# Prologue of the attention kernel reordered: batch 0 stacking split per projection tile, transpose and job banks reassigned, output-weight split moved earlier

A Trainium2 kernel in raw Bass, reviewed for correctness before it was run.

## The reference

~~~python
import numpy as np
import jax
import jax.numpy as jnp
def _softmax(x, axis=-1):
    return jax.nn.softmax(x, axis=axis)
def _gelu(x):
    return jax.nn.gelu(x, approximate=True)
def _silu(x):
    return jax.nn.silu(x)
def _sigmoid(x):
    return jax.nn.sigmoid(x)
def _layernorm(x, axis=-1, eps=1e-05):
    m = jnp.mean(x, axis=axis, keepdims=True)
    v = jnp.var(x, axis=axis, keepdims=True)
    return (x - m) / jnp.sqrt(v + eps)
def _scatter_add(tgt, idx, src, axis=0):
    return tgt.at[idx].add(src)
def _segment_sum(src, seg, n):
    return jax.ops.segment_sum(src, seg, n)
kernel_name = 'mk_adj_preln_d1_adj_r2_d31cf9'
def setup_inputs(seed: int=0):
    np.random.seed(seed)
    _w = jnp.asarray
    def _rec_inputs():
        import jax
        import jax.numpy as jnp
        _gk = jax.random.key(seed)
        x = 7.22e-05 + 1 * jax.random.normal(jax.random.fold_in(_gk, 1), (32, 256, 512), jnp.float32)
        _w = (1.0 + jnp.arange(256, dtype=jnp.float32)) ** (-0.5)
        _w = _w / _w.mean()
        _pij = jnp.clip(0.03125 * _w[:, None] * _w[None, :], 0.0, 1.0)
        _a = jax.random.uniform(jax.random.fold_in(_gk, 2), (32, 256, 256)) < _pij
        _a = jnp.logical_or(_a, jnp.swapaxes(_a, -1, -2))
        _a = jnp.logical_or(_a, jnp.eye(256, dtype=bool))
        _af = _a.astype(jnp.float32)
        _af = _af * jax.random.uniform(jax.random.fold_in(_gk, 3), (32, 256, 256), jnp.float32, 0.05, 4.42607)
        adj = _af
        return (x, adj)
    x, adj = _rec_inputs()
    def _L0_gnn_setup():
        import jax, jax.numpy as jnp
        import numpy as np
        NUM_HEADS = 16
        key = jax.random.key(seed)
        ks = jax.random.split(key, 7)
        B, N, D = (16, 256, 512)
        return {'x': jax.random.normal(ks[0], (B, N, D), dtype=jnp.float32), 'spatial_encoding': jax.random.normal(ks[1], (B, N, N), dtype=jnp.float32), 'edge_encoding': jax.random.normal(ks[2], (B, N, N), dtype=jnp.float32), 'Wq': jax.random.normal(ks[3], (D, D), dtype=jnp.float32) * D ** (-0.5), 'Wk': jax.random.normal(ks[4], (D, D), dtype=jnp.float32) * D ** (-0.5), 'Wv': jax.random.normal(ks[5], (D, D), dtype=jnp.float32) * D ** (-0.5), 'Wo': jax.random.normal(ks[6], (D, D), dtype=jnp.float32) * D ** (-0.5)}
    _L0_gnn_all = _L0_gnn_setup()
    _L0_gnn_in = {k: v for k, v in _L0_gnn_all.items() if k in ('Wq', 'Wk', 'Wv', 'Wo')}
    del _L0_gnn_all
    return {'x': x, 'adj': adj, 'L0_gnn_Wq': _L0_gnn_in['Wq'], 'L0_gnn_Wk': _L0_gnn_in['Wk'], 'L0_gnn_Wv': _L0_gnn_in['Wv'], 'L0_gnn_Wo': _L0_gnn_in['Wo']}
def reference(x, adj, L0_gnn_Wq, L0_gnn_Wk, L0_gnn_Wv, L0_gnn_Wo):
    import jax
    import jax.numpy as jnp
    def _L0_gnn_ref(x, spatial_encoding, edge_encoding, Wq, Wk, Wv, Wo):
        import jax, jax.numpy as jnp
        import numpy as np
        NUM_HEADS = 16
        B, N, D = x.shape
        H = NUM_HEADS
        hd = D // H
        scale = D ** (-0.5)
        def split_heads(t):
            return t.reshape(B, N, H, hd).transpose(0, 2, 1, 3)
        q = split_heads(x @ Wq.T)
        k = split_heads(x @ Wk.T)
        v = split_heads(x @ Wv.T)
        bias = (spatial_encoding + edge_encoding)[:, None]
        a = jnp.einsum('bhnd,bhmd->bhnm', q, k) * scale + bias
        row_nonzero = jnp.any(a != 0, axis=-1, keepdims=True)
        a = jnp.where(row_nonzero, a, -jnp.inf)
        p = jax.nn.softmax(a, axis=-1)
        p = jnp.where(jnp.isnan(p), 0.0, p)
        o = jnp.einsum('bhnm,bhmd->bhnd', p, v)
        o = o.transpose(0, 2, 1, 3).reshape(B, N, D)
        return o @ Wo.T
    h = jnp.maximum(_layernorm(x, axis=-1), 0.0)
    x = x + _L0_gnn_ref(h, adj, adj, L0_gnn_Wq, L0_gnn_Wk, L0_gnn_Wv, L0_gnn_Wo)
    return x
_drawn_inputs = setup_inputs
def setup_inputs(seed=0):
    import zlib
    import numpy as np
    out = dict(_drawn_inputs(seed))
    spreads = {}
    factors = {'L0_gnn_Wq': 2.92, 'L0_gnn_Wk': 2.868}
    for name, (base, spread) in spreads.items():
        noise = np.random.default_rng([zlib.crc32(name.encode()), seed]).standard_normal(out[name].shape)
        drawn = base * np.exp(spread * noise) if base else spread * noise
        out[name] = jnp.asarray(drawn.astype(out[name].dtype))
    for name, factor in factors.items():
        out[name] = (out[name] * factor).astype(out[name].dtype)
    return out
~~~

## The kernel before

This version passed the check below.

Parts that the change does not touch are left out, as marked.

~~~python
from contextlib import ExitStack
import concourse.bass as bass
from concourse import mybir
ALU = mybir.AluOpType
ACT = mybir.ActivationFunctionType
AX_X = mybir.AxisListType.X
F32 = mybir.dt.float32
F32R = mybir.dt.float32r
F16 = mybir.dt.float16
I32 = mybir.dt.int32
P = 128
HEADS = 16
EPS = 1e-5
GREATEST = 3.4e38
EXPONENT = 0x7F800000
LEAST_SCALE = 2.0 ** -100
W_TOP, SUM_TOP, H_TOP = 2.0 ** 14, 2.0 ** 15, 2.0 ** 9
PRODUCTS = {"qk": 24, "v": 12, "y": 12, "h": 4, "o": 4}
JOBS = {
    0: [("qk", 3, 0, 0, 12)],
    1: [("qk", 3, 0, 12, 24), ("v", 2, 0, 0, 2)],
    2: [("v", 2, 0, 2, 12), ("v", 3, 0, 0, 3)],
    3: [("v", 3, 0, 3, 12), ("o", 1, -1, 0, 4)],
    4: [("h", 0, 1, 0, 4), ("y", 0, -1, 0, 6)],
    5: [("y", 0, -1, 6, 9), ("h", 1, 1, 0, 4), ("y", 0, -1, 9, 12)],
    6: [("qk", 0, 1, 0, 12)],
    7: [("qk", 0, 1, 12, 24)],
    8: [("qk", 1, 1, 0, 12)],
    9: [("qk", 1, 1, 12, 24)],
    10: [("qk", 2, 1, 0, 12)],
    11: [("qk", 2, 1, 12, 24)],
    12: [("y", 1, -1, 0, 6)],
    13: [("y", 1, -1, 6, 12), ("o", 0, 0, 0, 4)],
    14: [("v", 0, 1, 0, 12)],
    15: [("v", 1, 1, 0, 12)],
}
ORDER = [j[:2] for hh in range(HEADS) for j in JOBS[hh] if j[3] == 0]
BANK = {job: i % 2 for i, job in enumerate(ORDER)}
PER_BATCH = {"h": 2, "qk": 4, "v": 4, "o": 2, "y": 2}
AHEAD = 3
SCORE_BANK = [hh % 3 for hh in range(HEADS - 1)] + [1]
def bank_before(hh):
    return next(n for n in range(1, HEADS) if SCORE_BANK[hh - n] == SCORE_BANK[hh])
def jobs_at(hh, first, last):
    return [j for j in JOBS[hh] if not (first and j[2] < 0) and not (last and j[2] > 0)]
def ended_before(hh, first, last):
    if hh:
        return [j[:3] for j in jobs_at(hh - 1, first, last)
                if j[4] == PRODUCTS[j[0]]]
    return [(kind, n, d - 1) for kind, n, d, _, end in JOBS[HEADS - 1]
            if end == PRODUCTS[kind] and not (first and d < 1)]
def attention_block(nc, x, adj, wq, wk, wv, wo_t, out):
    B, N, D = x.shape
    NT = N // P
    KT = D // P
    HD = D // HEADS
    G = P // HD
    HALF = D // 2
    HH = HEADS // 2
    VW = 2 * HD + 2
    ONES, LOW = HD, HD + 1
    FREE = 3 * HD
    PAIRS = HEADS // 2
    UNTOP = 1.0 / (W_TOP * H_TOP)
    V_UNTOP = 1.0 / (2.0 * SUM_TOP)
    HALF_SCALE = 0.5 * float(D) ** -0.5
    STACKED = 16 * 3
# ... lines 68 to 71 left out
    with ExitStack() as ctx:
        def sb(name, shape, dt=F32):
            return ctx.enter_context(nc.sbuf_tensor(name, shape, dt))
        def psum(name):
            return ctx.enter_context(nc.psum_tensor(name, [P, 512], F32))
        def sem(name):
            return ctx.enter_context(nc.semaphore(name))
        WQ, WK, WV = range(3)
# ... lines 80 to 83 left out
        TURNS = [(WQ, 0), (WK, 0), (WQ, 1), (WK, 1), (WV, 0), (WV, 1)]
        SUMMED = [(WQ, 1), (WV, 0), (WV, 1)]
# ... lines 86 to 97 left out
        BOUND = N // 4
# ... lines 99 to 110 left out
        EXTENT, SCALE, UNSCALE = range(3)
# ... lines 112 to 117 left out
        minus_half = sb("minus_half", [P, NT])
        rstd = sb("rstd", [P, NT])
        ident = sb("ident", [P, P])
        s_ps = [psum(f"s_ps{i}") for i in range(3)]
        pT_ps = [psum(f"pT_ps{i}") for i in range(2)]
        o_ps = psum("o_ps")
        o_sums = o_ps[:, :].rearrange("p (q c) -> p q c", c=P)
        job_ps = [psum(f"job_ps{i}") for i in range(2)] + [s_ps[0]]
        turn_ps = [pT_ps, s_ps[0:2], [s_ps[2], o_ps]]
        w_loaded = [[sem(f"w_loaded{i}_{half}") for half in range(2)] for i in range(3)]
        wo_loaded = [sem(f"wo_loaded{half}") for half in range(2)]
        w_extent, w_sum, w_scales = sem("w_extent"), sem("w_sum"), sem("w_scales")
        w_clamped, w_floored = sem("w_clamped"), sem("w_floored")
        first_scaled, w_scaled, w_turned = sem("first_scaled"), sem("w_scaled"), sem("w_turned")
        w_high, w_split = sem("w_high"), sem("w_split")
        q_scales = sem("q_scales")
        wo_high, wo_split = sem("wo_high"), sem("wo_split")
        ident_zero, constants = sem("ident_zero"), sem("constants")
        x_loaded, adj_loaded, res_loaded = sem("x_loaded"), sem("adj_loaded"), sem("res_loaded")
# ... lines 137 to 154 left out
        last_added, last_o, last_ended, last_y = sem("last_added"), sem("last_o"), sem("last_ended"), sem("last_y")
        stored = [sem(f"stored{i}") for i in range(NT)]
        went_on = {e: sem(f"went_on_{e}") for e in ("dve", "pool", "sp")}
        block = ctx.enter_context(nc.Block())
        def settled(engine, name):
            engine.sem_inc(went_on[name], 1)
        def weight_waits(engine, i, half):
            engine.wait_ge(w_split, TURNS.index((i, half)) + 1)
        def bank(kind, n, b):
            if isinstance(b, int) and (kind, n, b) == ("h", 1, 0):
                return 1 - BANK[kind, n]
            return BANK[kind, n]
        def count(kind, n, b):
            return b * PER_BATCH[kind] + (n + 1)
        def head_no(b, hh):
            return b * HEADS + hh
        def stack_count(half, b):
            return b * (2 * STACKED) + STACKED * (half + 1)
        @block.sync
        def _(sp):
            def stack(half, b, first):
                sp.wait_ge(taken["qk"], count("qk", 2 * half + 1, b))
                settled(sp, "sp")
                if not first:
                    sp.wait_ge(scores_ready, head_no(b, 0) + (HH * (half + 1) - HEADS))
                    settled(sp, "sp")
                for j in range(G):
                    for r, pair in enumerate((slice(1, 3), slice(0, 3, 2), slice(1, 4, 2))):
                        sp.dma_start(qk_stack[HD * r:HD * (r + 1), half, j, :, :, :].bitcast(F32),
                                     qk_parts[HD * j:HD * (j + 1), half, pair, :, :].bitcast(F32)
                                     ).then_inc(stacked[j], 16)
            def load_tokens(b):
                sp.wait_ge(h_ready, b)
                settled(sp, "sp")
                sp.dma_start(x_in[:, :, :], x_d[b]).then_inc(x_loaded, 16)
            sp.dma_start(x_in[:, :, :], x_d[0]).then_inc(x_loaded, 16)
            w_d = [w.rearrange("(c p) k -> p c k", p=P) for w in (wq, wk, wv)]
            for i, half in TURNS:
                sp.dma_start(w_in[i][:, 2 * half:2 * half + 2, :], w_d[i][:, 2 * half:2 * half + 2, :]
                             ).then_inc(w_loaded[i][half], 16)
            sp.dma_start(adj_in[:, :, :], adj_d[0]).then_inc(adj_loaded, 16)
            for half in range(2):
                sp.dma_start(wo_in[half][:, :, :],
                             wo_t.rearrange("(k p) n -> p k n", p=P)[:, 2 * half:2 * half + 2, :]
                             ).then_inc(wo_loaded[half], 16)
            sp.dma_start(x_res[:, :, :], x_d[0]).then_inc(res_loaded, 16)
            load_tokens(1)
            stack(0, 0, True)
            def body(b, first, last):
                if not last:
                    sp.wait_ge(adj_copied, b + 1)
                    settled(sp, "sp")
                    sp.dma_start(adj_in[:, :, :], adj_d[b + 1]).then_inc(adj_loaded, 16)
                stack(1, b, first)
                if not (last or isinstance(b, int) and b + 2 == B):
                    load_tokens(b + 2)
                if not first:
                    store(b - 1, 0)
                if not last:
                    stack(0, b + 1, False)
                if not first:
                    store(b - 1, 1)
                    sp.dma_start(x_res[:, :, :], x_d[b]).then_inc(res_loaded, 16)
            def store(b, t):
                sp.wait_ge(y_ready, b * NT + (t + 1))
                settled(sp, "sp")
                sp.dma_start(out_d[b, :, t, :], y[:, t, :]).then_inc(stored[t], 16)
            body(0, True, False)
            with sp.Fori(1, B - 2) as b:
# ... lines 224 to 226 left out
            for t in range(NT):
                sp.wait_ge(last_y, t + 1)
                sp.dma_start(out_d[B - 1, :, t, :], y[:, t, :]).then_inc(stored[t], 16)
            for t in range(NT):
                sp.wait_ge(stored[t], 16 * B)
        @block.tensor
        def _(pe):
            last_in = {}
            def begin(kind, n, d, b):
                i = bank(kind, n, b + d)
                if i in last_in:
                    was, m, e = last_in[i]
                    pe.wait_ge(taken[was], count(was, m, b + e))
                last_in[i] = (kind, n, d)
            def product(dst, lhs, rhs, start, stop):
# ... lines 242 to 247 left out
            oT = (oT_hi, oT_lo)
            def job(kind, n, d, start, stop, b):
                ps = job_ps[bank(kind, n, b + d)]
                if start == 0:
# ... lines 252 to 258 left out
                elif kind == "qk":
                    half = PRODUCTS["qk"] // 2
                    if n == 0 and start == 0:
                        pe.wait_ge(taken["h"], count("h", 0, b + d))
                    if n == 0 and start <= half // 2 < stop:
                        pe.wait_ge(taken["h"], count("h", 1, b + d))
                    for i, w in enumerate((WQ, WK)):
                        if start < (i + 1) * half and stop > i * half:
# ... lines 267 to 274 left out
                elif kind == "o":
                    if start == 0:
                        pe.wait_ge(o_ready, (b + d) * PAIRS + 4 * (n + 1))
                    for k, t in [divmod(i, NT) for i in range(start, stop)]:
                        end = nc.tensor.transpose(ps[:, k * N + t * P:k * N + (t + 1) * P],
                                                  o[:, t, (2 * n + k) * P:(2 * n + k + 1) * P], ident[:, :])
                else:
                    half = PRODUCTS["y"] // 2
                    if n == 0 and start == 0:
                        pe.wait_ge(taken["o"], count("o", 0, b + d))
                    if n == 0 and start <= half < stop:
                        pe.wait_ge(taken["o"], count("o", 1, b + d))
                    end = product(ps[:, :], [lambda k, v=v: v[:, k, n * P:(n + 1) * P] for v in oT],
                                  [lambda k, w=w: w[:, k, :] for w in (wo_hi, wo_lo)], start, stop)
                if stop == PRODUCTS[kind]:
                    end.then_inc(ended[kind], 1)
            def scores(b, hh, early=False):
                if hh % HH < G:
                    pe.wait_ge(stacked[hh % G], stack_count(hh // HH, b))
                if not early:
                    pe.wait_ge(shifted, head_no(b, hh) + (1 - bank_before(hh)))
                stack = qk_stack[:, hh // HH, hh % G, :, hh % HH // G, :]
                for t in range(NT):
                    end = nc.tensor.matmul(s_ps[SCORE_BANK[hh]][:, t * N:(t + 1) * N], stack[:, 0, t * P:(t + 1) * P],
                                           stack[:, 1, :], start=True, stop=True)
                end.then_inc(scores_ready, 1)
            def transpose_probs(b, hh, early):
# ... lines 302 to 304 left out
                for m in range(NT):
                    for t in range(NT):
                        end = nc.tensor.transpose(pT_ps[hh % 2][:, m * N + t * P:m * N + (t + 1) * P],
                                                  probs[hh % 2][:, t, m * P:(m + 1) * P], ident[:, :])
                end.then_inc(pT_ready, 1)
            def values(b, hh, early):
                if hh % HH == 0:
                    pe.wait_ge(taken["v"], count("v", 2 * (hh // HH) + 1, b))
                if hh % 2 == 0 and not early:
                    pe.wait_ge(factor_ready, b * PAIRS + hh // 2)
                pe.wait_ge(pT_split, head_no(b, hh) + 1)
                for t in range(NT):
                    q = (hh % 2) * NT + t
                    ps = o_ps[:, q * P:(q + 1) * P]
                    for m in range(NT):
                        hi = pT_hi[hh % 4][:, m, t * P:(t + 1) * P]
                        lo = pT_lo[hh % 4][:, m, t * P:(t + 1) * P]
                        v = v_parts[:, m, hh, :]
                        nc.tensor.matmul(ps[:, 0:LOW + HD], hi, v[:, 0:LOW + HD], start=m == 0, stop=False)
                        end = nc.tensor.matmul(ps[:, 0:HD + 1], lo, v[:, 0:HD + 1], start=False, stop=m == NT - 1)
                end.then_inc(pv_done, 1)
            def turn(i, half):
                at = TURNS.index((i, half))
                if at == 0:
                    pe.wait_ge(first_scaled, 1)
                else:
                    pe.wait_ge(w_scaled, at)
                if at >= 3:
                    pe.wait_ge(w_split, at - 2)
                for k in range(KT):
                    for t in range(2):
                        col = (k % 2) * HALF + t * P
                        end = nc.tensor.transpose(turn_ps[at % 3][k // 2][:, col:col + P],
                                                  w_in[i][:, 2 * half + t, k * P:(k + 1) * P], ident[:, :])
                end.then_inc(w_turned, 1)
            pe.wait_ge(constants, 3)
            turn(WQ, 0)
            for n in range(2):
                job("h", n, 0, 0, 4, 0)
            turn(WK, 0)
            weight_waits(pe, WQ, 0)
            job("qk", 0, 0, 0, 12, 0)
            weight_waits(pe, WK, 0)
            job("qk", 0, 0, 12, 24, 0)
            job("qk", 1, 0, 0, 24, 0)
            turn(WQ, 1)
            turn(WK, 1)
            turn(WV, 0)
            turn(WV, 1)
            weight_waits(pe, WV, 0)
            scores(0, 0, True)
            job("v", 0, 0, 0, 12, 0)
            scores(0, 1, True)
            job("qk", 2, 0, 0, 24, 0)
            job("v", 1, 0, 0, 12, 0)
            weight_waits(pe, WV, 1)
            scores(0, 2, True)
            def body(b, first, last):
                for hh in range(HEADS):
                    transpose_probs(b, hh, first and hh < 2)
                    if hh + AHEAD < HEADS:
                        scores(b, hh + AHEAD)
                    elif not last:
                        scores(b + 1, hh + AHEAD - HEADS)
                    for was in range(hh - 2, hh) if hh % 2 == 0 else ():
                        if was >= 0:
                            values(b, was, first and was < 2)
                        elif not first:
                            values(b - 1, HEADS + was, False)
                    for kind, n, d, start, stop in jobs_at(hh, first, last):
                        job(kind, n, d, start, stop, b)
                for i, (kind, n, d) in last_in.items():
                    last_in[i] = (kind, n, d - 1)
# ... lines 378 to 392 left out
            def last_product(n, start, stop):
                if start == 0:
                    begin("y", n, -1, B)
                    pe.wait_ge(taken["o"], count("o", 0, B - 1))
                elif start == 6:
                    pe.wait_ge(last_taken, 1)
# ... lines 399 to 415 left out
        def _(act):
# ... lines 417 to 422 left out
            def sum_weight(i, half):
                spare = [y[:, k, :] for k in range(2)] if i == WQ else [
                    minus[half][:, k, :, :].rearrange("p t n -> p (t n)") for k in range(2)]
                act.wait_ge(w_loaded[i][half], 16)
                for k in range(2):
                    at = 2 * half + k
                    end = nc.scalar.activation(spare[k], w_in[i][:, at, :], ACT.Abs,
                                               accum_out=w_scale[:, i, EXTENT, at:at + 1])
                end.then_inc(w_sum, 1)
            def high_weight(i, half):
                at = TURNS.index((i, half))
                act.wait_ge(w_turned, at + 1)
                for j in range(2):
                    end = nc.scalar.activation(w_hi[i][:, 2 * j:2 * j + 2, half * HALF:(half + 1) * HALF],
                                               turn_ps[at % 3][j][:, :].rearrange("p (k n) -> p k n", k=2), ACT.Copy)
                end.then_inc(w_high, 1)
            def high_out_weight(half):
                act.wait_ge(o_scaled, half + 1)
                nc.scalar.activation(wo_hi[:, 2 * half:2 * half + 2, :], wo_in[half][:, :, :],
                                     ACT.Copy).then_inc(wo_high, 1)
            def take(kind, n, b, early=False):
                ps = job_ps[bank(kind, n, b)]
                if kind == "y" and not (isinstance(b, int) and b == 0):
                    act.wait_ge(stored[n], b * 16)
                act.wait_ge(ended[kind], count(kind, n, b))
                if kind == "h":
                    nc.scalar.activation(hT_hi[:, 2 * n:2 * n + 2, :], ps[:, :].rearrange("p (k n) -> p k n", k=2),
                                         ACT.Relu).then_inc(high["h"], 1)
                elif kind == "qk":
                    nc.scalar.activation(qk_parts[:, n // 2, 1, n % 2, :], ps[:, 0:N], ACT.Copy,
                                         scale=q_scale[:, n:n + 1])
                    nc.scalar.activation(qk_parts[:, n // 2, 2, n % 2, :], ps[:, N:2 * N], ACT.Copy,
                                         scale=UNTOP).then_inc(high["qk"], 1)
                elif kind == "v":
                    t, half = n % NT, n // NT
                    if not early:
                        act.wait_ge(pv_done, head_no(b, 0) + (HH * (half + 1) - HEADS))
                    nc.scalar.activation(v_parts[:, t, half * HH:(half + 1) * HH, 0:HD],
                                         ps[:, 0:HALF].rearrange("p (h d) -> p h d", d=HD), ACT.Copy,
                                         scale=V_UNTOP).then_inc(high["v"], 1)
                elif kind == "o":
                    nc.scalar.activation(oT_hi[:, 2 * n:2 * n + 2, :], ps[:, :].rearrange("p (k n) -> p k n", k=2),
                                         ACT.Copy).then_inc(high["o"], 1)
                else:
                    nc.scalar.activation(y[:, n, :], ps[:, :], ACT.Copy).then_inc(taken["y"], 1)
            def copy_outputs(b, pair, early):
                act.wait_ge(pv_done, head_no(b, 2 * pair + 2))
                if not early:
                    act.wait_ge(o_ready, b * PAIRS + (pair - 1))
                nc.scalar.activation(o_raw[pair % 2][:, :, :],
                                     o_ps[:, :].rearrange("p (q c) -> p q c", c=P)[:, :, 0:LOW + HD],
                                     ACT.Copy).then_inc(o_copied, 1)
            def exponentials(b, hh, early):
                act.wait_ge(shifted, head_no(b, hh) + 1)
# ... lines 477 to 483 left out
            def high_probs(b, hh, early):
# ... lines 485 to 487 left out
                nc.scalar.activation(pT_hi[hh % 4][:, :, :], pT_ps[hh % 2][:, :].rearrange("p (m n) -> p m n", m=NT),
                                     ACT.Copy).then_inc(pT_high, 1)
            def copy_adj(b):
                act.wait_ge(adj_loaded, (b + 1) * 16)
                if not (isinstance(b, int) and b == 0):
                    act.wait_ge(shifted, head_no(b, 0))
                nc.scalar.activation(adj_now[:, :, :], adj_in[:, :, :], ACT.Copy).then_inc(adj_copied, 1)
            scale_first_weight()
            high_weight(WQ, 0)
            for n in range(2):
                take("h", n, 0)
            high_weight(WK, 0)
            sum_weight(WQ, 1)
            sum_weight(WV, 0)
            act.wait_ge(q_scales, 1)
            take("qk", 0, 0, True)
            sum_weight(WV, 1)
            take("qk", 1, 0, True)
            for i, half in TURNS[2:]:
                high_weight(i, half)
            copy_adj(0)
            exponentials(0, 0, True)
            take("v", 0, 0, True)
            act.wait_ge(q_scales, 2)
            take("qk", 2, 0, True)
            def body(b, first, last):
                for hh in range(HEADS):
                    if hh % 2:
                        if hh > 1:
                            copy_outputs(b, hh // 2 - 1, first and hh < 7)
                        elif not first:
                            copy_outputs(b - 1, PAIRS - 1, False)
                    if hh + 1 < HEADS:
                        exponentials(b, hh + 1, first and hh + 1 < 2)
                    elif not last:
                        exponentials(b + 1, 0, False)
                    for kind, n, d in ended_before(hh, first, last):
                        take(kind, n, b + d, first and (kind, d) in (("v", 0), ("qk", 0)))
                    if first and hh in (3, 5):
                        high_out_weight(hh // 2 - 1)
                    if hh == HEADS - 3 and not last:
                        copy_adj(b + 1)
                    high_probs(b, hh, first and hh < 4)
            body(0, True, False)
            with act.Fori(1, B - 1) as b:
                body(b, False, False)
            body(B - 1, False, True)
            for k in range(2, KT):
                act.wait_ge(last_turned, k - 1)
                nc.scalar.activation(oT_hi[:, k, :], s_ps[0][:, (k % 2) * N:(k % 2 + 1) * N], ACT.Copy
                                     ).then_inc(last_high, 1)
        @block.vector
        def _(dve):
# ... lines 541 to 550 left out
            def weight_extent(i, half):
                part = slice(2 * half, 2 * half + 2)
                dve.wait_ge(w_loaded[i][half], 16)
                nc.vector.tensor_reduce(w_scale[:, i, EXTENT, part], w_in[i][:, part, :], AX_X, ALU.max,
                                        apply_absolute_value=True).then_inc(w_extent, 1)
            def weight_scales(i, half):
                part = slice(2 * half, 2 * half + 2)
                at = TURNS.index((i, half))
                if (i, half) in SUMMED:
                    dve.wait_ge(w_sum, SUMMED.index((i, half)) + 1)
                else:
                    dve.wait_ge(w_extent, [t for t in TURNS if t not in SUMMED].index((i, half)) + 1)
                nc.vector.tensor_scalar(w_scale[:, i, EXTENT, part], w_scale[:, i, EXTENT, part], LEAST_SCALE,
                                        1.0 / (SUM_TOP if (i, half) in SUMMED else W_TOP), ALU.max, ALU.mult
                                        ).then_inc(w_clamped, 1)
                dve.wait_ge(w_clamped, at + 1)
                nc.vector.tensor_scalar(w_scale[:, i, SCALE, part].bitcast(I32),
                                        w_scale[:, i, EXTENT, part].bitcast(I32),
                                        EXPONENT, None, ALU.bitwise_and).then_inc(w_floored, 1)
                dve.wait_ge(w_floored, at + 1)
                nc.vector.reciprocal(w_scale[:, i, UNSCALE, part], w_scale[:, i, SCALE, part]).then_inc(w_scales, 1)
            def query_scales(half):
                part = slice(2 * half, 2 * half + 2)
                nc.vector.scalar_tensor_tensor(q_scale[:, part], w_scale[:, WQ, SCALE, part],
                                               W_TOP / H_TOP * HALF_SCALE, w_scale[:, WK, SCALE, part],
                                               ALU.mult, ALU.mult).then_inc(q_scales, 1)
                dve.wait_ge(q_scales, half + 1)
            def low_weight(i, half):
                at = TURNS.index((i, half))
                dve.wait_ge(w_high, at + 1)
                for j in range(2):
                    cols = slice(half * HALF, (half + 1) * HALF)
                    end = nc.vector.tensor_tensor(
                        w_lo[i][:, 2 * j:2 * j + 2, cols],
                        turn_ps[at % 3][j][:, :].rearrange("p (k n) -> p k n", k=2),
                        w_hi[i][:, 2 * j:2 * j + 2, cols], ALU.subtract)
                end.then_inc(w_split, 1)
            def take(kind, n, b):
                if kind == "y":
                    return
                ps = job_ps[bank(kind, n, b)]
                dve.wait_ge(high[kind], count(kind, n, b))
                if kind == "h":
                    nc.vector.scalar_tensor_tensor(hT_lo[:, 2 * n:2 * n + 2, :].rearrange("p k n -> p (k n)"),
                                                   ps[:, :], 0.0,
                                                   hT_hi[:, 2 * n:2 * n + 2, :].rearrange("p k n -> p (k n)"),
                                                   ALU.max, ALU.subtract).then_inc(taken["h"], 1)
                elif kind == "qk":
                    parts = qk_parts[:, n // 2, :, n % 2, :]
                    nc.vector.scalar_tensor_tensor(parts[:, 0, :], ps[:, 0:N], q_scale[:, n:n + 1],
                                                   parts[:, 1, :].bitcast(F32), ALU.mult, ALU.subtract)
                    nc.vector.scalar_tensor_tensor(parts[:, 3, :], ps[:, N:2 * N], UNTOP,
                                                   parts[:, 2, :].bitcast(F32),
                                                   ALU.mult, ALU.subtract).then_inc(taken["qk"], 1)
                elif kind == "v":
                    t, half = n % NT, n // NT
                    part = v_parts[:, t, half * HH:(half + 1) * HH, :]
                    nc.vector.scalar_tensor_tensor(part[:, :, LOW:LOW + HD],
                                                   ps[:, 0:HALF].rearrange("p (h d) -> p h d", d=HD), V_UNTOP,
                                                   part[:, :, 0:HD], ALU.mult, ALU.subtract).then_inc(taken["v"], 1)
                elif kind == "o":
                    nc.vector.tensor_tensor(oT_lo[:, 2 * n:2 * n + 2, :], ps[:, :].rearrange("p (k n) -> p k n", k=2),
                                            oT_hi[:, 2 * n:2 * n + 2, :].bitcast(F32), ALU.subtract).then_inc(taken["o"], 1)
            def shift(b, hh, early):
                pair = hh // 2
                if hh % 2 == 0 and not early:
# ... lines 617 to 632 left out
            def any_nonzero(b, pair):
                dve.wait_ge(folded2, b * PAIRS + (pair + 1))
                nc.vector.tensor_reduce(some[pair % 2][:, :], bounds[:, pair % 4, :, :], AX_X, ALU.max,
                                        apply_absolute_value=True).then_inc(some_ready, 1)
                dve.wait_ge(o_copied, b * PAIRS + (pair + 1))
                nc.vector.reciprocal(o_sums[:, :, FREE], o_sums[:, :, ONES]).then_inc(rcp_ready, 1)
# ... lines 639 to 650 left out
            weight_extent(WK, 1)
            low_weight(WQ, 0)
            for n in range(2):
                take("h", n, 0)
            low_weight(WK, 0)
            dve.wait_ge(w_scales, 2)
            query_scales(0)
            weight_scales(WQ, 1)
            weight_scales(WK, 1)
            take("qk", 0, 0)
            weight_scales(WV, 0)
            weight_scales(WV, 1)
            take("qk", 1, 0)
            dve.wait_ge(w_scales, 4)
            query_scales(1)
            for i, half in TURNS[2:]:
                low_weight(i, half)
            shift(0, 0, True)
            take("v", 0, 0)
            shift(0, 1, True)
            moments_of(1)
            take("qk", 2, 0)
            def body(b, first, last):
                for hh in range(HEADS):
                    if hh + 2 < HEADS:
                        shift(b, hh + 2, first and hh + 2 < 4)
                    elif not last:
                        shift(b + 1, hh + 2 - HEADS, False)
                    pair = None
                    if hh % 2 and not (first and hh == 1):
                        pair = (b, hh // 2 - 1) if hh > 1 else (b - 1, PAIRS - 1)
                        any_nonzero(*pair)
                    for kind, n, d in ended_before(hh, first, last):
                        take(kind, n, b + d)
                    if pair:
                        factors(*pair, first and hh < 6)
# ... lines 687 to 697 left out
            def last_outputs():
                pair = PAIRS - 1
                dve.wait_ge(folded2, B * PAIRS)
                nc.vector.tensor_reduce(some[pair % 2][:, :], bounds[:, pair % 4, :, :], AX_X, ALU.max,
                                        apply_absolute_value=True).then_inc(some_ready, 1)
                dve.wait_ge(pv_done, B * HEADS)
                nc.vector.reciprocal(o_sums[:, :, FREE], o_sums[:, :, ONES]).then_inc(rcp_ready, 1)
                factors(B - 1, pair, False)
                dve.wait_ge(o_ready, (B - 1) * PAIRS + pair - 1)
                nc.vector.tensor_copy(o_raw[pair % 2][:, :, 0:HD], o_sums[:, :, 0:HD]).then_inc(last_added, 1)
                dve.wait_ge(last_added, 1)
                nc.vector.tensor_tensor(o_raw[pair % 2][:, :, 0:HD], o_sums[:, :, LOW:LOW + HD],
                                        o_raw[pair % 2][:, :, 0:HD], ALU.add).then_inc(last_added, 1)
                dve.wait_ge(last_added, 2)
                dve.wait_ge(factor_ready, B * PAIRS)
# ... lines 713 to 731 left out
        def _(pool):
# ... lines 733 to 756 left out
            def divide(b, pair):
                pool.wait_ge(factor_ready, b * PAIRS + (pair + 1))
                nc.gpsimd.tensor_tensor(o_raw[pair % 2][:, :, 0:HD], o_raw[pair % 2][:, :, 0:HD],
                                        o_raw[pair % 2][:, :, LOW:LOW + HD], ALU.add).then_inc(o_added, 1)
                pool.wait_ge(o_added, b * PAIRS + (pair + 1))
                col = 2 * pair * HD
# ... lines 763 to 767 left out
            def residual(b, t):
                if t == 0:
                    pool.wait_ge(res_loaded, (b + 1) * 16)
                pool.wait_ge(taken["y"], count("y", t, b))
                nc.gpsimd.tensor_tensor(y[:, t, :], y[:, t, :], x_res[:, t, :], ALU.add).then_inc(y_ready, 1)
            def fold(b, pair, early):
# ... lines 774 to 781 left out
                nc.gpsimd.tensor_tensor(f2, f1[:, :, 0:N // 4], f1[:, :, N // 4:N // 2],
                                        ALU.add).then_inc(folded2, 1)
            def low_out_weight(half):
                pool.wait_ge(wo_high, half + 1)
                nc.gpsimd.tensor_tensor(wo_lo[:, 2 * half:2 * half + 2, :], wo_in[half][:, :, :],
                                        wo_hi[:, 2 * half:2 * half + 2, :].bitcast(F32),
                                        ALU.subtract).then_inc(wo_split, 1)
            def scale_weight(i, half):
                pool.wait_ge(w_scales, TURNS.index((i, half)) + 1)
                for k in range(2 * half, 2 * half + 2):
                    end = nc.gpsimd.tensor_scalar(w_in[i][:, k, :], w_in[i][:, k, :],
                                                  w_scale[:, i, UNSCALE, k:k + 1], 1.0, ALU.mult, ALU.mult)
                end.then_inc(w_scaled, 1)
            def scale_out_weight(half):
                pool.wait_ge(wo_loaded[half], 16)
                for k in range(2):
                    row = wo_in[half][:, k, :]
                    end = nc.gpsimd.tensor_scalar(row, row, w_scale[:, WV, SCALE, 2 * half + k:2 * half + k + 1],
                                                  2.0 * SUM_TOP / H_TOP, ALU.mult, ALU.mult)
                end.then_inc(o_scaled, 1)
            normalise(0, True)
            for i, half in TURNS[1:]:
                scale_weight(i, half)
            for half in range(2):
                scale_out_weight(half)
            normalise(1, False)
            fold(0, 0, True)
            def body(b, first, last):
                for hh in range(HEADS):
                    if hh % 2 == 1:
                        if hh + 2 < HEADS:
                            fold(b, hh // 2 + 1, first and hh // 2 + 1 < 2)
                        elif not last:
                            fold(b + 1, 0, False)
                        if hh > 1:
                            divide(b, hh // 2 - 1)
                        elif not first:
                            divide(b - 1, PAIRS - 1)
                    if not (first or last) and hh == 1:
                        normalise(b + 1, False)
                    if first and hh in (5, 7):
                        low_out_weight((hh - 5) // 2)
                    for kind, n, d in ended_before(hh, first, last):
                        if kind == "y":
                            residual(b + d, n)
            body(0, True, False)
            with pool.Fori(1, B - 1) as b:
                body(b, False, False)
            body(B - 1, False, True)
_OUT = (32, 256, 512)
def kernel(x, adj, L0_gnn_Wq, L0_gnn_Wk, L0_gnn_Wv, L0_gnn_Wo):
# ... lines 833 to 845 left out
    args = [nc.dram_tensor(name, a.shape, mybir.dt.from_np(a.dtype), kind="ExternalInput").ap()
            for name, a in laid_out.items()]
    out = nc.dram_tensor("out", _OUT, mybir.dt.float32, kind="ExternalOutput").ap()
# ... lines 849 to 852 left out
~~~

## The change

The change shortens the start-up of batch 0. Scores of heads 0 to 3 should start as soon as projection tile `qk` 0 has been taken, so the first stack is split into `first_stack(0)` and `first_stack(1)`, and the `stacked` counts move up by one group. The weight transposes use a new PSUM rotation, `TURN_BANKS`, so that `s_ps[0:2]`, the score banks of heads 0 and 1, come free before the value weights are split, and `qk` 2 runs ahead of the value jobs. `OTHER_BANK` reassigns the job banks of the first trip, and most of the output-weight split moves into idle time in the prologue.

~~~diff
--- before.py
+++ after.py
@@ -35,8 +35,9 @@
     15: [("v", 1, 1, 0, 12)],
 }
 ORDER = [j[:2] for hh in range(HEADS) for j in JOBS[hh] if j[3] == 0]
 BANK = {job: i % 2 for i, job in enumerate(ORDER)}
+OTHER_BANK = [("h", 1, 0), ("v", 1, 0), ("qk", 3, 0), ("v", 2, 0), ("v", 3, 0), ("h", 1, 1)]
 PER_BATCH = {"h": 2, "qk": 4, "v": 4, "o": 2, "y": 2}
 AHEAD = 3
 SCORE_BANK = [hh % 3 for hh in range(HEADS - 1)] + [1]
 def bank_before(hh):
@@ -123,8 +124,9 @@
         o_ps = psum("o_ps")
         o_sums = o_ps[:, :].rearrange("p (q c) -> p q c", c=P)
         job_ps = [psum(f"job_ps{i}") for i in range(2)] + [s_ps[0]]
         turn_ps = [pT_ps, s_ps[0:2], [s_ps[2], o_ps]]
+        TURN_BANKS = [0, 1, 2, 1, 0, 2]
         w_loaded = [[sem(f"w_loaded{i}_{half}") for half in range(2)] for i in range(3)]
         wo_loaded = [sem(f"wo_loaded{half}") for half in range(2)]
         w_extent, w_sum, w_scales = sem("w_extent"), sem("w_sum"), sem("w_scales")
         w_clamped, w_floored = sem("w_clamped"), sem("w_floored")
@@ -160,17 +162,17 @@
             engine.sem_inc(went_on[name], 1)
         def weight_waits(engine, i, half):
             engine.wait_ge(w_split, TURNS.index((i, half)) + 1)
         def bank(kind, n, b):
-            if isinstance(b, int) and (kind, n, b) == ("h", 1, 0):
+            if isinstance(b, int) and (kind, n, b) in OTHER_BANK:
                 return 1 - BANK[kind, n]
             return BANK[kind, n]
         def count(kind, n, b):
             return b * PER_BATCH[kind] + (n + 1)
         def head_no(b, hh):
             return b * HEADS + hh
         def stack_count(half, b):
-            return b * (2 * STACKED) + STACKED * (half + 1)
+            return b * (2 * STACKED) + STACKED * (half + 2)
         @block.sync
         def _(sp):
             def stack(half, b, first):
                 sp.wait_ge(taken["qk"], count("qk", 2 * half + 1, b))
@@ -181,8 +183,15 @@
                 for j in range(G):
                     for r, pair in enumerate((slice(1, 3), slice(0, 3, 2), slice(1, 4, 2))):
                         sp.dma_start(qk_stack[HD * r:HD * (r + 1), half, j, :, :, :].bitcast(F32),
                                      qk_parts[HD * j:HD * (j + 1), half, pair, :, :].bitcast(F32)
+                                     ).then_inc(stacked[j], 16)
+            def first_stack(n):
+                sp.wait_ge(taken["qk"], count("qk", n, 0))
+                for j in range(G):
+                    for r, pair in enumerate((slice(1, 3), slice(0, 3, 2), slice(1, 4, 2))):
+                        sp.dma_start(qk_stack[HD * r:HD * (r + 1), 0, j, :, n, :].bitcast(F32),
+                                     qk_parts[HD * j:HD * (j + 1), 0, pair, n, :].bitcast(F32)
                                      ).then_inc(stacked[j], 16)
             def load_tokens(b):
                 sp.wait_ge(h_ready, b)
                 settled(sp, "sp")
@@ -198,9 +207,10 @@
                              wo_t.rearrange("(k p) n -> p k n", p=P)[:, 2 * half:2 * half + 2, :]
                              ).then_inc(wo_loaded[half], 16)
             sp.dma_start(x_res[:, :, :], x_d[0]).then_inc(res_loaded, 16)
             load_tokens(1)
-            stack(0, 0, True)
+            for n in range(2):
+                first_stack(n)
             def body(b, first, last):
                 if not last:
                     sp.wait_ge(adj_copied, b + 1)
                     settled(sp, "sp")
@@ -288,9 +298,11 @@
                                   [lambda k, w=w: w[:, k, :] for w in (wo_hi, wo_lo)], start, stop)
                 if stop == PRODUCTS[kind]:
                     end.then_inc(ended[kind], 1)
             def scores(b, hh, early=False):
-                if hh % HH < G:
+                if isinstance(b, int) and b == 0 and hh < HH:
+                    pe.wait_ge(stacked[hh % G], STACKED * (hh // G + 1))
+                elif hh % HH < G:
                     pe.wait_ge(stacked[hh % G], stack_count(hh // HH, b))
                 if not early:
                     pe.wait_ge(shifted, head_no(b, hh) + (1 - bank_before(hh)))
                 stack = qk_stack[:, hh // HH, hh % G, :, hh % HH // G, :]
@@ -329,13 +341,13 @@
                     pe.wait_ge(first_scaled, 1)
                 else:
                     pe.wait_ge(w_scaled, at)
                 if at >= 3:
-                    pe.wait_ge(w_split, at - 2)
+                    pe.wait_ge(w_split, TURN_BANKS.index(TURN_BANKS[at]) + 1)
                 for k in range(KT):
                     for t in range(2):
                         col = (k % 2) * HALF + t * P
-                        end = nc.tensor.transpose(turn_ps[at % 3][k // 2][:, col:col + P],
+                        end = nc.tensor.transpose(turn_ps[TURN_BANKS[at]][k // 2][:, col:col + P],
                                                   w_in[i][:, 2 * half + t, k * P:(k + 1) * P], ident[:, :])
                 end.then_inc(w_turned, 1)
             pe.wait_ge(constants, 3)
             turn(WQ, 0)
@@ -350,16 +362,19 @@
             turn(WQ, 1)
             turn(WK, 1)
             turn(WV, 0)
             turn(WV, 1)
+            weight_waits(pe, WQ, 1)
+            weight_waits(pe, WK, 1)
+            job("qk", 2, 0, 0, 12, 0)
+            scores(0, 0, True)
+            job("qk", 2, 0, 12, 24, 0)
+            scores(0, 1, True)
             weight_waits(pe, WV, 0)
-            scores(0, 0, True)
             job("v", 0, 0, 0, 12, 0)
-            scores(0, 1, True)
-            job("qk", 2, 0, 0, 24, 0)
-            job("v", 1, 0, 0, 12, 0)
             weight_waits(pe, WV, 1)
             scores(0, 2, True)
+            job("v", 1, 0, 0, 12, 0)
             def body(b, first, last):
                 for hh in range(HEADS):
                     transpose_probs(b, hh, first and hh < 2)
                     if hh + AHEAD < HEADS:
@@ -433,9 +448,9 @@
                 at = TURNS.index((i, half))
                 act.wait_ge(w_turned, at + 1)
                 for j in range(2):
                     end = nc.scalar.activation(w_hi[i][:, 2 * j:2 * j + 2, half * HALF:(half + 1) * HALF],
-                                               turn_ps[at % 3][j][:, :].rearrange("p (k n) -> p k n", k=2), ACT.Copy)
+                                               turn_ps[TURN_BANKS[at]][j][:, :].rearrange("p (k n) -> p k n", k=2), ACT.Copy)
                 end.then_inc(w_high, 1)
             def high_out_weight(half):
                 act.wait_ge(o_scaled, half + 1)
                 nc.scalar.activation(wo_hi[:, 2 * half:2 * half + 2, :], wo_in[half][:, :, :],
@@ -502,15 +517,19 @@
             act.wait_ge(q_scales, 1)
             take("qk", 0, 0, True)
             sum_weight(WV, 1)
             take("qk", 1, 0, True)
-            for i, half in TURNS[2:]:
-                high_weight(i, half)
+            high_weight(WQ, 1)
+            high_weight(WK, 1)
+            high_weight(WV, 0)
             copy_adj(0)
+            high_weight(WV, 1)
             exponentials(0, 0, True)
-            take("v", 0, 0, True)
+            high_out_weight(0)
             act.wait_ge(q_scales, 2)
             take("qk", 2, 0, True)
+            take("v", 0, 0, True)
+            high_out_weight(1)
             def body(b, first, last):
                 for hh in range(HEADS):
                     if hh % 2:
                         if hh > 1:
@@ -522,13 +541,13 @@
                     elif not last:
                         exponentials(b + 1, 0, False)
                     for kind, n, d in ended_before(hh, first, last):
                         take(kind, n, b + d, first and (kind, d) in (("v", 0), ("qk", 0)))
-                    if first and hh in (3, 5):
-                        high_out_weight(hh // 2 - 1)
-                    if hh == HEADS - 3 and not last:
+                    if hh == HEADS - 3 and not (first or last):
                         copy_adj(b + 1)
                     high_probs(b, hh, first and hh < 4)
+                    if hh == HEADS - 3 and first:
+                        copy_adj(b + 1)
             body(0, True, False)
             with act.Fori(1, B - 1) as b:
                 body(b, False, False)
             body(B - 1, False, True)
@@ -581,9 +600,9 @@
                 for j in range(2):
                     cols = slice(half * HALF, (half + 1) * HALF)
                     end = nc.vector.tensor_tensor(
                         w_lo[i][:, 2 * j:2 * j + 2, cols],
-                        turn_ps[at % 3][j][:, :].rearrange("p (k n) -> p k n", k=2),
+                        turn_ps[TURN_BANKS[at]][j][:, :].rearrange("p (k n) -> p k n", k=2),
                         w_hi[i][:, 2 * j:2 * j + 2, cols], ALU.subtract)
                 end.then_inc(w_split, 1)
             def take(kind, n, b):
                 if kind == "y":
@@ -662,15 +681,17 @@
             weight_scales(WV, 1)
             take("qk", 1, 0)
             dve.wait_ge(w_scales, 4)
             query_scales(1)
-            for i, half in TURNS[2:]:
-                low_weight(i, half)
+            low_weight(WQ, 1)
+            low_weight(WK, 1)
+            low_weight(WV, 0)
             shift(0, 0, True)
+            low_weight(WV, 1)
+            shift(0, 1, True)
+            take("qk", 2, 0)
             take("v", 0, 0)
-            shift(0, 1, True)
             moments_of(1)
-            take("qk", 2, 0)
             def body(b, first, last):
                 for hh in range(HEADS):
                     if hh + 2 < HEADS:
                         shift(b, hh + 2, first and hh + 2 < 4)
@@ -803,8 +824,9 @@
             for i, half in TURNS[1:]:
                 scale_weight(i, half)
             for half in range(2):
                 scale_out_weight(half)
+            low_out_weight(0)
             normalise(1, False)
             fold(0, 0, True)
             def body(b, first, last):
                 for hh in range(HEADS):
@@ -818,10 +840,10 @@
                         elif not first:
                             divide(b - 1, PAIRS - 1)
                     if not (first or last) and hh == 1:
                         normalise(b + 1, False)
-                    if first and hh in (5, 7):
-                        low_out_weight((hh - 5) // 2)
+                    if first and hh == 1:
+                        low_out_weight(1)
                     for kind, n, d in ended_before(hh, first, last):
                         if kind == "y":
                             residual(b + d, n)
             body(0, True, False)
~~~

## The check

The check is the build for the chip, then a run in the instruction-level simulator with its race detector on. The run must end, and the outputs must be finite and agree with the reference within bounds. The ways it can end:

A. it passes
B. a data race: two accesses to the same memory (SBUF, PSUM or DRAM) that nothing orders, a PSUM bank conflict among them
C. a semaphore race: a wait that different increments can meet, or an increment or clear that is not ordered with a wait and can change what the wait sees
D. deadlock or hang: instructions wait on each other for ever, whether the build finds the cycle, the simulator stops, or the run times out
E. NaN or inf turns up in an output or on the way
F. wrong values: finite, but they differ from the reference by more than the check allows
G. a read of memory that was never written or still holds another tile's data, or an access out of bounds
H. the build refuses the kernel: no space, an operand or instruction that the hardware rules do not allow, or a check of the builder such as low-precision accumulation
I. the chip stops the program with an error

## The review, before the run

**`stacked[j]` (least trusted).** SP's DMAs increment it and PE waits on it. `first_stack(0)` adds 3×16 = 48 to each `stacked[j]`, and `first_stack(1)` adds another 48. `stack(1,0)` then brings it to 144 and `stack(0,1)` to 192. The totals agree with `STACKED * (half + 2)`: 144 for (1,0), 192 for (0,1), 240 for (1,1).

Totals are not enough, because a threshold must be reachable only through the intended DMAs. PE waits `stacked[hh % G] >= STACKED * (hh // G + 1)`, which is 48 for heads 0–3. The only gate on `first_stack(1)` is `sp.wait_ge(taken["qk"], count("qk", n, 0))`, i.e. 2.

PE issues `qk` 0 and `qk` 1 long before `scores(0, 0, True)`, so `taken["qk"]` can reach 2 before PE passes any 48-wait. All six DMAs for one j may then be in flight on one semaphore. Two from n=0 and one from n=1 also make 48, as do partial increments. The Trainium skill's page "DMA: Bandwidth & Descriptors" says completion is not FIFO per issuing engine and asks for one semaphore per in-flight slot. Sharing the SP queue is therefore no defence.

The same defect recurs at 96. `stack(1,0)` needs `taken["qk"] >= 4`, and `qk` 3 ends on PE at hh=1. The 96-waits of heads 5, 6 and 7 come at hh=2, 3 and 4. DVE can take `qk` 3 at its hh=2 without them, so increments toward 144 can meet a wait for 96.

The old code did not have this. All four 48-waits (heads 0–2 in the prologue, head 3 at hh=0) preceded job `qk` 3, which gated `stack(1,0)`. In later batches, the waits of heads 8–11 precede the end of `qk` 1 of the next batch. Other loads keep separate semaphores (`w_loaded[i][half]`, `wo_loaded[half]`, `stored[t]`).

**Transpose banks: safe.** `TURN_BANKS` [0,1,2,1,0,2] gives reuse waits of `w_split` 2, 1 and 3 for turns 3, 4 and 5, each covering the earlier occupant. `s_ps[0:2]` last holds WK,1, and `weight_waits(pe, WK, 1)` (4) precedes scores 0 and 1. `s_ps[2]` and `o_ps` last hold WV,1, and the wait for 6 precedes score 2. `pT_ps` last holds WV,0, and the wait for 5 precedes `transpose_probs`.

**Job banks: safe.** The sequence is h0:0, h1:1, qk0:1, qk1:0, qk2:1, v0:0, v1:0, qk3:1, v2:0, v3:1, then h0:0 and h1:1 of batch 1. `begin` derives its wait from `last_in`, and all engines call the same `bank`. Every flipped job is issued and taken with integer b, `v` 1 being taken at hh=0 of `body(0)`. v0 and v1 of batch 1 return to banks 0 and 1 before the loop.

**Deadlock: none found.** `shift(0,0)` needs score 0, which needs `w_split` 4, already issued by DVE, plus `copy_adj(0)`, which precedes `high_weight(WV, 1)`. `v` 1 needs `taken["v"]` 1, which needs only earlier work. Pool's `low_out_weight(0)` waits for ACT after `exponentials(0,0)`, which needs nothing from pool's later `normalise(1)`. `copy_adj(1)` waits for 16 shifts, and `shift(0,15)` does not need ACT's later work.

**Shapes and coverage: safe.** `first_stack` copies [32, 2, 256] on both sides. Heads 0–3 read n=0 and heads 4–7 read n=1. Batch 1 rewrites `qk_parts` half 0 only after PE's 96-waits.

**Output weights.** `scale_out_weight` follows the wait for all six scales, and the `wo_high` and `o_scaled` counts match. The allocations are not shown, so aliasing is a small residue.

**Numerics.** The arithmetic is unchanged. Completions in issue order would give right values, so the exposure is to the race detector.

A 0.19, B 0.12, C 0.59, D 0.04, E 0.01, F 0.02, G 0.01, H 0.01, I 0.01
Forecast: C.

## The result

The version failed with a semaphore race.

~~~text
SemaphoreRace: SP (I-80) increments semaphore 148:stacked0 from 48 to 64 and is not ordered after PE (I-436)'s wait for it >= 48, which can be met by SP (I-67) (incremented it to 16), SP (I-68) (incremented it to 32), SP (I-69) (incremented it to 48) and also by SP (I-68) (incremented it to 32), SP (I-69) (incremented it to 48) and this update: on hardware the wait may pass after either.
~~~

## The repair

A later version passed the same check. Against the failing version:

~~~diff
--- before.py
+++ after.py
@@ -139,18 +139,19 @@
         adj_copied = sem("adj_copied")
         stats_done, moments = sem("stats_done"), sem("moments")
         mean_turned, eps_added = sem("mean_turned"), sem("eps_added")
         rstd_ready, h_ready = sem("rstd_ready"), sem("h_ready")
         ended = {k: sem(f"ended_{k}") for k in PER_BATCH}
         high = {k: sem(f"high_{k}") for k in PER_BATCH if k != "y"}
         taken = {k: sem(f"taken_{k}") for k in PER_BATCH}
         o_scaled = sem("o_scaled")
         stacked = [sem(f"stacked{j}") for j in range(G)]
+        late_stacked = [sem(f"late_stacked{j}") for j in range(G)]
         scores_ready, shifted, exp_done = sem("scores_ready"), sem("shifted"), sem("exp_done")
         pT_ready, pT_high, pT_split = sem("pT_ready"), sem("pT_high"), sem("pT_split")
         pv_done, folded1 = sem("pv_done"), sem("folded1")
         folded2 = sem("folded2")
         some_ready, rcp_ready = sem("some_ready"), sem("rcp_ready")
         factor_ready, o_ready = sem("factor_ready"), sem("o_ready")
         o_added = sem("o_added")
         o_copied, y_ready = sem("o_copied"), sem("y_ready")
         last_turned, last_high, last_taken = sem("last_turned"), sem("last_high"), sem("last_taken")
@@ -165,19 +166,19 @@
         def bank(kind, n, b):
             if isinstance(b, int) and (kind, n, b) in OTHER_BANK:
                 return 1 - BANK[kind, n]
             return BANK[kind, n]
         def count(kind, n, b):
             return b * PER_BATCH[kind] + (n + 1)
         def head_no(b, hh):
             return b * HEADS + hh
         def stack_count(half, b):
-            return b * (2 * STACKED) + STACKED * (half + 2)
+            return b * (2 * STACKED) + STACKED * (half + 1)
         @block.sync
         def _(sp):
             def stack(half, b, first):
                 sp.wait_ge(taken["qk"], count("qk", 2 * half + 1, b))
                 settled(sp, "sp")
                 if not first:
                     sp.wait_ge(scores_ready, head_no(b, 0) + (HH * (half + 1) - HEADS))
                     settled(sp, "sp")
                 for j in range(G):
@@ -185,19 +186,19 @@
                         sp.dma_start(qk_stack[HD * r:HD * (r + 1), half, j, :, :, :].bitcast(F32),
                                      qk_parts[HD * j:HD * (j + 1), half, pair, :, :].bitcast(F32)
                                      ).then_inc(stacked[j], 16)
             def first_stack(n):
                 sp.wait_ge(taken["qk"], count("qk", n, 0))
                 for j in range(G):
                     for r, pair in enumerate((slice(1, 3), slice(0, 3, 2), slice(1, 4, 2))):
                         sp.dma_start(qk_stack[HD * r:HD * (r + 1), 0, j, :, n, :].bitcast(F32),
                                      qk_parts[HD * j:HD * (j + 1), 0, pair, n, :].bitcast(F32)
-                                     ).then_inc(stacked[j], 16)
+                                     ).then_inc((stacked, late_stacked)[n][j], 16)
             def load_tokens(b):
                 sp.wait_ge(h_ready, b)
                 settled(sp, "sp")
                 sp.dma_start(x_in[:, :, :], x_d[b]).then_inc(x_loaded, 16)
             sp.dma_start(x_in[:, :, :], x_d[0]).then_inc(x_loaded, 16)
             w_d = [w.rearrange("(c p) k -> p c k", p=P) for w in (wq, wk, wv)]
             for i, half in TURNS:
                 sp.dma_start(w_in[i][:, 2 * half:2 * half + 2, :], w_d[i][:, 2 * half:2 * half + 2, :]
                              ).then_inc(w_loaded[i][half], 16)
@@ -293,20 +294,20 @@
                     if n == 0 and start == 0:
                         pe.wait_ge(taken["o"], count("o", 0, b + d))
                     if n == 0 and start <= half < stop:
                         pe.wait_ge(taken["o"], count("o", 1, b + d))
                     end = product(ps[:, :], [lambda k, v=v: v[:, k, n * P:(n + 1) * P] for v in oT],
                                   [lambda k, w=w: w[:, k, :] for w in (wo_hi, wo_lo)], start, stop)
                 if stop == PRODUCTS[kind]:
                     end.then_inc(ended[kind], 1)
             def scores(b, hh, early=False):
-                if isinstance(b, int) and b == 0 and hh < HH:
-                    pe.wait_ge(stacked[hh % G], STACKED * (hh // G + 1))
+                if isinstance(b, int) and b == 0 and G <= hh < HH:
+                    pe.wait_ge(late_stacked[hh % G], STACKED)
                 elif hh % HH < G:
                     pe.wait_ge(stacked[hh % G], stack_count(hh // HH, b))
                 if not early:
                     pe.wait_ge(shifted, head_no(b, hh) + (1 - bank_before(hh)))
                 stack = qk_stack[:, hh // HH, hh % G, :, hh % HH // G, :]
                 for t in range(NT):
                     end = nc.tensor.matmul(s_ps[SCORE_BANK[hh]][:, t * N:(t + 1) * N], stack[:, 0, t * P:(t + 1) * P],
                                            stack[:, 1, :], start=True, stop=True)
                 end.then_inc(scores_ready, 1)
~~~

## Which parts matter

Each of these was run through the same check:

- only the part of the repair at lines 148 to 148 (from `scores_ready, shifted, exp_done = sem("scores_ready"), sem("shifted"),`) of the failing version: failed with a semaphore race, as before
- only the part of the repair at lines 174 to 174 (from `return b * (2 * STACKED) + STACKED * (half + 2)`) of the failing version: failed with a semaphore race, as before
- the repair without its part at lines 174 to 174 (from `return b * (2 * STACKED) + STACKED * (half + 2)`) of the failing version: deadlocked ("DeadlockException: Deadlock detected! / simulate(): machine quiescent with 41 timeline(s) still parked — deadlock: /   core 0 I-2069: parked on SemWait { wait: SyncWait { sync_type: semaphore, id: 157, ant_name: Some("shifted"), wait_mode: sem_ge_imm, wait_value: Some(1), wait_reg: None }, receive_overhead_ns: 8 }")
- the repair without its part at lines 194 to 194 (from `).then_inc(stacked[j], 16)`) of the failing version: failed with a semaphore race, as before
- the repair without its part at lines 302 to 303 (from `if isinstance(b, int) and b == 0 and hh < HH:`) of the failing version: deadlocked ("DeadlockException: Deadlock detected! / simulate(): machine quiescent with 10 timeline(s) still parked — deadlock: /   core 0 I-2099: parked on SemWait { wait: SyncWait { sync_type: semaphore, id: 134, ant_name: Some("ended_qk"), wait_mode: sem_ge_imm, wait_value: Some(4), wait_reg: None }, receive_overhead_ns: 8 }")

## Why

`stacked[j]` is one counter that the SP's stack DMAs raise and the PE's `scores` waits on. The change split batch 0's first stack into `first_stack(0)` and `first_stack(1)`, both ending in `).then_inc(stacked[j], 16)`. Heads 0 to 3 still wait for 48 of it, now half of what the two calls add, with `pe.wait_ge(stacked[hh % G], STACKED * (hh // G + 1))`.

With `G` = 128 / 32 = 4 and three DMAs per j, `first_stack(0)` issues twelve DMAs. I-67, I-68 and I-69 are its three for j = 0, so the twelve end at I-78. One wait follows, and I-80 is the first DMA of `first_stack(1)`, also for j = 0. Three increments of 16 make 48, and I-80 takes the counter from 48 to 64.

The only gate on `first_stack(1)` is `sp.wait_ge(taken["qk"], count("qk", n, 0))`, which is 2. The PE issues `qk` 0 and `qk` 1 in the prologue before `scores(0, 0, True)`, and taking them needs no score. So I-80 can be in flight while the PE has yet to pass its wait for 48. I-68, I-69 and I-80 also sum to 48, and that is the alternative the tool prints.

By the code, the same fault recurs at 96. Heads 5, 6 and 7 wait for 96 after the PE has ended `qk` 3, and the take of `qk` 3, which holds back `stack(1, 0)`, does not need those waits. The tool message shows one race, so this second place is read from the code, not seen in a run.

The repair sends the DMAs for n = 1 to `late_stacked`:

- **Line 194**, `(stacked, late_stacked)[n][j]`, removes the foreign increments. The repair without it still raced.
- **Lines 302–303** make heads 4 to 7 wait for 48 of `late_stacked`. Without them the PE reaches `scores(0, 4)` at hh = 1, ahead of the job `("qk", 3, 0, 12, 24)` in the same trip. It waits for `stacked[0]` to reach 96. Those increments now come only from `stack(1, 0)`, which waits for `qk` 3 to be taken. ACT's take of `qk` 3 waits for `ended["qk"]` to reach 4, the wait the tool prints.
- **Line 174** puts `stack_count` back to `STACKED * (half + 1)`. Without it `scores(0, 0, True)`, in the PE's prologue, waits for 96. The missing 48 come from `stack(1, 0)`, which needs `qk` 3, and the PE issues that later, in `body(0)`. The parked wait for `shifted` to reach 1 has the value of ACT's `exponentials(0, 0)`. Alone, this line left the race.
- **Line 148** only declares the semaphores; alone it left the race.

This is a cure. `late_stacked[j]` receives only three increments in all, so its wait for 48 has one possible cause. `stacked[j]` gets nothing beyond 48 until `stack(1, 0)`, and `qk` 3 ends on the PE at hh = 1, after the waits of heads 0 to 3 in the prologue and at hh = 0.

`TURN_BANKS`, `OTHER_BANK`, the reordered prologue jobs and the earlier output-weight split have nothing to do with it: the repair leaves them alone and passes. `first_stack` also still lacks the `settled` call that `stack` has.

Not settled: whether any simulated value would have come out wrong, and which race the run without line 194 reported, since its message is not printed.

## On a chip

Yes, it can do harm if `first_stack(1)` is issued while a DMA of `first_stack(0)` is still landing: the PE may then read rows of `qk_stack` that have not arrived and compute wrong scores without an error. The Trainium skill's page "DMA: Bandwidth & Descriptors" says a DMA runs on up to 16 engines that finish independently and each add to its semaphore, that a later DMA's early increments can fill an earlier one's count, and that stale reads from this were seen on trn2 in one test program. How often the timing would allow it in this kernel is not shown.

## The review in hindsight

The review named the cause and the letter. The deciding step was to refuse the matching totals, "Totals are not enough, because a threshold must be reachable only through the intended DMAs", and then to look for what holds back the next increments. It found only `taken["qk"]` at 2, which does not depend on any of the PE's 48-waits.

Its sum "Two from n=0 and one from n=1 also make 48" is the alternative in the tool's message.

Comparing with the old code was sound too. There `qk` 3, issued on the PE after the waits of heads 0 to 3, gated the next increments. The repair returns `stacked` to that order.

The second place it named, the waits for 96 of heads 5 to 7, follows from the code but does not appear in the tool message, which shows one race. No real flaw stands out.

## What to carry to other kernels

When one batch of DMAs is split into two that raise the same semaphore, correct totals do not suffice. For every wait below the final total, find what holds back the next increment until the waiter has passed or the DMAs it counts have landed; if nothing does, hold the second group back with such a wait or, as here, give it its own semaphore. A shared issuing queue does not help, since DMA completions are not ordered by it. When increments move to another counter, move every threshold with them: two partial repairs here deadlocked because waits still counted increments that had moved.
